# Attention stage on the Vector engine: the per-tile loop is re-ordered so that the residual and statistics work follows the next tile's evacuation

A Trainium2 kernel in raw Bass, reviewed for correctness before it was run.

## The reference

~~~python
import numpy as np
import jax
import jax.numpy as jnp
def _softmax(x, axis=-1):
    return jax.nn.softmax(x, axis=axis)
def _gelu(x):
    return jax.nn.gelu(x, approximate=True)
def _silu(x):
    return jax.nn.silu(x)
def _sigmoid(x):
    return jax.nn.sigmoid(x)
def _layernorm(x, axis=-1, eps=1e-05):
    m = jnp.mean(x, axis=axis, keepdims=True)
    v = jnp.var(x, axis=axis, keepdims=True)
    return (x - m) / jnp.sqrt(v + eps)
def _scatter_add(tgt, idx, src, axis=0):
    return tgt.at[idx].add(src)
def _segment_sum(src, seg, n):
    return jax.ops.segment_sum(src, seg, n)
kernel_name = 'mk_perceiver_d1_seqx_r4_918283'
def setup_inputs(seed: int=0):
    np.random.seed(seed)
    _w = jnp.asarray
    def _rec_inputs():
        import jax
        import jax.numpy as jnp
        _rk = jax.random.key(seed)
        x = 7.22e-05 + 1 * jax.random.normal(jax.random.fold_in(_rk, 1), (16, 64, 512), jnp.float32)
        _lenS = 64 - jax.random.randint(jax.random.fold_in(_rk, 7), (16,), 0, max(1, 64 // 4) + 1, jnp.int32)
        _lenS2 = 1601 - jax.random.randint(jax.random.fold_in(_rk, 8), (16,), 0, max(1, 1601 // 4) + 1, jnp.int32)
        _ctx_1024P = jax.random.normal(jax.random.fold_in(_rk, 11), (16, 16, 256), jnp.float32)
        _ctx_1024c = jax.random.dirichlet(jax.random.fold_in(_rk, 511), 0.3 * jnp.ones((16,), jnp.float32), (16, 1601))
        _ctx_1024t = jnp.einsum('bsk,bkd->bsd', _ctx_1024c, _ctx_1024P)
        _ctx_1024t = _ctx_1024t * jax.lax.rsqrt(jnp.mean(jnp.square(_ctx_1024t)) + 1e-12) * 0.953939
        ctx_1024 = -0.000673644 + 1.00013 * (_ctx_1024t + 0.3 * jax.random.normal(jax.random.fold_in(_rk, 611), (16, 1601, 256), jnp.float32))
        return (x, ctx_1024)
    x, ctx_1024 = _rec_inputs()
    def _L0_xattn_setup():
        import jax, jax.numpy as jnp
        import numpy as np
        B, S1, S2, DCA = (2, 512, 256, 16)
        QDIM, KDIM, H = (512, 256, 16)
        HD = QDIM // H
        SCALE = HD ** (-0.5)
        EPS = 1e-06
        DCA_WEIGHT = 1.0
        def _ln(t, w, b):
            m = jnp.mean(t, axis=-1, keepdims=True)
            v = jnp.var(t, axis=-1, keepdims=True)
            return (t - m) * jax.lax.rsqrt(v + EPS) * w + b
        def _attn(q, k, v):
            s = jnp.einsum('bhqd,bhkd->bhqk', q, k) * SCALE
            p = jax.nn.softmax(s, axis=-1)
            return jnp.einsum('bhqk,bhkd->bhqd', p, v)
        key = jax.random.key(seed)
        ks = jax.random.split(key, 8)
        w = lambda k, shape: jax.random.normal(k, shape, jnp.float32) * 0.02
        return {'x': jax.random.normal(ks[0], (B, S1, QDIM), jnp.float32), 'y': jax.random.normal(ks[1], (B, S2 + DCA, KDIM), jnp.float32), 'Wq': w(ks[2], (QDIM, QDIM)), 'bq': jnp.zeros((QDIM,), jnp.float32), 'Wk': w(ks[3], (KDIM, QDIM)), 'bk': jnp.zeros((QDIM,), jnp.float32), 'Wv': w(ks[4], (KDIM, QDIM)), 'bv': jnp.zeros((QDIM,), jnp.float32), 'Wkv_dca': w(ks[5], (KDIM, 2 * QDIM)), 'bkv_dca': jnp.zeros((2 * QDIM,), jnp.float32), 'qn_w': jnp.ones((HD,), jnp.float32), 'qn_b': jnp.zeros((HD,), jnp.float32), 'kn_w': jnp.ones((HD,), jnp.float32), 'kn_b': jnp.zeros((HD,), jnp.float32), 'kn_dca_w': jnp.ones((HD,), jnp.float32), 'kn_dca_b': jnp.zeros((HD,), jnp.float32), 'Wo': w(ks[6], (QDIM, QDIM)), 'bo': jnp.zeros((QDIM,), jnp.float32)}
    _L0_xattn_all = _L0_xattn_setup()
    _L0_xattn_in = {k: v for k, v in _L0_xattn_all.items() if k in ('Wq', 'bq', 'Wk', 'bk', 'Wv', 'bv', 'Wkv_dca', 'bkv_dca', 'qn_w', 'qn_b', 'kn_w', 'kn_b', 'kn_dca_w', 'kn_dca_b', 'Wo', 'bo')}
    del _L0_xattn_all
    def _L0_attn_setup():
        import jax, jax.numpy as jnp
        import numpy as np
        EPS = 1e-06
        ROPE_BASE = 10000.0
        def _rmsnorm(x, w):
            var = jnp.mean(x * x, axis=-1, keepdims=True)
            return x * jax.lax.rsqrt(var + EPS) * w
        def _rope(t):
            S, D = (t.shape[-2], t.shape[-1])
            inv_freq = 1.0 / ROPE_BASE ** (jnp.arange(0, D, 2, dtype=jnp.float32) / D)
            ang = jnp.arange(S, dtype=jnp.float32)[:, None] * inv_freq
            cos = jnp.concatenate([jnp.cos(ang), jnp.cos(ang)], axis=-1)
            sin = jnp.concatenate([jnp.sin(ang), jnp.sin(ang)], axis=-1)
            t1, t2 = jnp.split(t, 2, axis=-1)
            rot = jnp.concatenate([-t2, t1], axis=-1)
            return t * cos + rot * sin
        key = jax.random.key(seed)
        ks = jax.random.split(key, 9)
        B, S, H = (2, 512, 512)
        Hq, Hkv, D = (16, 4, 128)
        s = 0.02
        return {'x': jax.random.normal(ks[0], (B, S, H), jnp.float32), 'q_project': jax.random.normal(ks[1], (Hq * D, H), jnp.float32) * s, 'k_project': jax.random.normal(ks[2], (Hkv * D, H), jnp.float32) * s, 'v_project': jax.random.normal(ks[3], (Hkv * D, H), jnp.float32) * s, 'q_bias': jax.random.normal(ks[4], (Hq * D,), jnp.float32) * s, 'k_bias': jax.random.normal(ks[5], (Hkv * D,), jnp.float32) * s, 'v_bias': jax.random.normal(ks[6], (Hkv * D,), jnp.float32) * s, 'o_project': jax.random.normal(ks[7], (H, Hq * D), jnp.float32) * s, 'ln_weight': jnp.ones((H,), jnp.float32)}
    _L0_attn_all = _L0_attn_setup()
    _L0_attn_in = {k: v for k, v in _L0_attn_all.items() if k in ('q_project', 'k_project', 'v_project', 'q_bias', 'k_bias', 'v_bias', 'o_project', 'ln_weight')}
    del _L0_attn_all
    def _L0_ffn_setup():
        import jax, jax.numpy as jnp
        import numpy as np
        E = 8
        K = 2
        CAP = 128
        H = 512
        F = 2048
        key = jax.random.key(seed)
        ks = jax.random.split(key, 6)
        inp = {'hidden_states': jax.random.normal(ks[0], (2, 256, H), jnp.float32), 'router_w': jax.random.normal(ks[1], (E, H), jnp.float32) * (0.01 / np.sqrt(H)), 'w1': jax.random.normal(ks[2], (F, H), jnp.float32) * (1.0 / np.sqrt(H)), 'b1': jax.random.normal(ks[3], (F,), jnp.float32) * 0.01, 'w2': jax.random.normal(ks[4], (H, F), jnp.float32) * (1.0 / np.sqrt(F)), 'b2': jax.random.normal(ks[5], (H,), jnp.float32) * 0.01}
        return inp
    _L0_ffn_all = _L0_ffn_setup()
    _L0_ffn_in = {k: v for k, v in _L0_ffn_all.items() if k in ('router_w', 'w1', 'b1', 'w2', 'b2')}
    del _L0_ffn_all
    return {'x': x, 'ctx_1024': ctx_1024, 'L0_xattn_Wq': _L0_xattn_in['Wq'], 'L0_xattn_bq': _L0_xattn_in['bq'], 'L0_xattn_Wk': _L0_xattn_in['Wk'], 'L0_xattn_bk': _L0_xattn_in['bk'], 'L0_xattn_Wv': _L0_xattn_in['Wv'], 'L0_xattn_bv': _L0_xattn_in['bv'], 'L0_xattn_Wkv_dca': _L0_xattn_in['Wkv_dca'], 'L0_xattn_bkv_dca': _L0_xattn_in['bkv_dca'], 'L0_xattn_qn_w': _L0_xattn_in['qn_w'], 'L0_xattn_qn_b': _L0_xattn_in['qn_b'], 'L0_xattn_kn_w': _L0_xattn_in['kn_w'], 'L0_xattn_kn_b': _L0_xattn_in['kn_b'], 'L0_xattn_kn_dca_w': _L0_xattn_in['kn_dca_w'], 'L0_xattn_kn_dca_b': _L0_xattn_in['kn_dca_b'], 'L0_xattn_Wo': _L0_xattn_in['Wo'], 'L0_xattn_bo': _L0_xattn_in['bo'], 'L0_attn_q_project': _L0_attn_in['q_project'], 'L0_attn_k_project': _L0_attn_in['k_project'], 'L0_attn_v_project': _L0_attn_in['v_project'], 'L0_attn_q_bias': _L0_attn_in['q_bias'], 'L0_attn_k_bias': _L0_attn_in['k_bias'], 'L0_attn_v_bias': _L0_attn_in['v_bias'], 'L0_attn_o_project': _L0_attn_in['o_project'], 'L0_attn_ln_weight': _L0_attn_in['ln_weight'], 'L0_ffn_router_w': _L0_ffn_in['router_w'], 'L0_ffn_w1': _L0_ffn_in['w1'], 'L0_ffn_b1': _L0_ffn_in['b1'], 'L0_ffn_w2': _L0_ffn_in['w2'], 'L0_ffn_b2': _L0_ffn_in['b2']}
def reference(x, ctx_1024, L0_xattn_Wq, L0_xattn_bq, L0_xattn_Wk, L0_xattn_bk, L0_xattn_Wv, L0_xattn_bv, L0_xattn_Wkv_dca, L0_xattn_bkv_dca, L0_xattn_qn_w, L0_xattn_qn_b, L0_xattn_kn_w, L0_xattn_kn_b, L0_xattn_kn_dca_w, L0_xattn_kn_dca_b, L0_xattn_Wo, L0_xattn_bo, L0_attn_q_project, L0_attn_k_project, L0_attn_v_project, L0_attn_q_bias, L0_attn_k_bias, L0_attn_v_bias, L0_attn_o_project, L0_attn_ln_weight, L0_ffn_router_w, L0_ffn_w1, L0_ffn_b1, L0_ffn_w2, L0_ffn_b2):
    import jax
    import jax.numpy as jnp
    def _L0_xattn_ref(x, y, Wq, bq, Wk, bk, Wv, bv, Wkv_dca, bkv_dca, qn_w, qn_b, kn_w, kn_b, kn_dca_w, kn_dca_b, Wo, bo):
        import jax, jax.numpy as jnp
        import numpy as np
        B, S1, S2, DCA = (2, 512, 256, 16)
        QDIM, KDIM, H = (512, 256, 16)
        HD = QDIM // H
        SCALE = HD ** (-0.5)
        EPS = 1e-06
        DCA_WEIGHT = 1.0
        def _ln(t, w, b):
            m = jnp.mean(t, axis=-1, keepdims=True)
            v = jnp.var(t, axis=-1, keepdims=True)
            return (t - m) * jax.lax.rsqrt(v + EPS) * w + b
        def _attn(q, k, v):
            s = jnp.einsum('bhqd,bhkd->bhqk', q, k) * SCALE
            p = jax.nn.softmax(s, axis=-1)
            return jnp.einsum('bhqk,bhkd->bhqd', p, v)
        b, s1, _ = x.shape
        y_dca = y[:, -DCA:, :]
        y_main = y[:, :-DCA, :]
        kv_dca = (y_dca @ Wkv_dca + bkv_dca).reshape(b, DCA, 2, H, HD)
        k_dca = _ln(kv_dca[:, :, 0], kn_dca_w, kn_dca_b)
        v_dca = kv_dca[:, :, 1]
        s2 = y_main.shape[1]
        q = _ln((x @ Wq + bq).reshape(b, s1, H, HD), qn_w, qn_b)
        kv = jnp.concatenate([y_main @ Wk + bk, y_main @ Wv + bv], axis=-1)
        kv = kv.reshape(b, s2, H, 2 * HD)
        k = _ln(kv[..., :HD], kn_w, kn_b)
        v = kv[..., HD:]
        qT = q.transpose(0, 2, 1, 3)
        ctx = _attn(qT, k.transpose(0, 2, 1, 3), v.transpose(0, 2, 1, 3))
        ctx = ctx.transpose(0, 2, 1, 3).reshape(b, s1, QDIM)
        ctx_dca = _attn(qT, k_dca.transpose(0, 2, 1, 3), v_dca.transpose(0, 2, 1, 3))
        ctx_dca = ctx_dca.transpose(0, 2, 1, 3).reshape(b, s1, QDIM)
        ctx = ctx + DCA_WEIGHT * ctx_dca
        return ctx @ Wo + bo
    def _L0_attn_ref(x, q_project, k_project, v_project, q_bias, k_bias, v_bias, o_project, ln_weight):
        import jax, jax.numpy as jnp
        import numpy as np
        EPS = 1e-06
        ROPE_BASE = 10000.0
        def _rmsnorm(x, w):
            var = jnp.mean(x * x, axis=-1, keepdims=True)
            return x * jax.lax.rsqrt(var + EPS) * w
        def _rope(t):
            S, D = (t.shape[-2], t.shape[-1])
            inv_freq = 1.0 / ROPE_BASE ** (jnp.arange(0, D, 2, dtype=jnp.float32) / D)
            ang = jnp.arange(S, dtype=jnp.float32)[:, None] * inv_freq
            cos = jnp.concatenate([jnp.cos(ang), jnp.cos(ang)], axis=-1)
            sin = jnp.concatenate([jnp.sin(ang), jnp.sin(ang)], axis=-1)
            t1, t2 = jnp.split(t, 2, axis=-1)
            rot = jnp.concatenate([-t2, t1], axis=-1)
            return t * cos + rot * sin
        B, S, _ = x.shape
        Hq, Hkv, D = (16, 4, 128)
        rep = Hq // Hkv
        h = _rmsnorm(x, ln_weight)
        q = h @ q_project.T + q_bias
        k = h @ k_project.T + k_bias
        v = h @ v_project.T + v_bias
        q = q.reshape(B, S, Hq, D).transpose(0, 2, 1, 3)
        k = k.reshape(B, S, Hkv, D).transpose(0, 2, 1, 3)
        v = v.reshape(B, S, Hkv, D).transpose(0, 2, 1, 3)
        q = _rope(q)
        k = _rope(k)
        qg = q.reshape(B, Hkv, rep, S, D)
        scale = jnp.float32(1.0) / jnp.sqrt(jnp.float32(D))
        scores = jnp.einsum('bgrqd,bgkd->bgrqk', qg, k) * scale
        mask = jnp.where(jnp.tril(jnp.ones((S, S), bool)), 0.0, -jnp.inf).astype(scores.dtype)
        attn = jax.nn.softmax(scores + mask, axis=-1)
        out = jnp.einsum('bgrqk,bgkd->bgrqd', attn, v)
        out = out.reshape(B, Hq, S, D).transpose(0, 2, 1, 3).reshape(B, S, Hq * D)
        return out @ o_project.T
    def _L0_ffn_ref(hidden_states, router_w, w1, b1, w2, b2):
        import jax, jax.numpy as jnp
        import numpy as np
        E = 8
        K = 2
        CAP = 128
        H = 512
        F = 2048
        orig_shape = hidden_states.shape
        x = hidden_states.reshape(-1, H)
        N = x.shape[0]
        logits = x @ router_w.T
        probs = jax.nn.softmax(logits, axis=-1)
        top_p, top_i = jax.lax.top_k(probs, K)
        expert_flat = top_i.T.reshape(-1)
        probs_flat = top_p.T.reshape(-1)
        token_idx = jnp.tile(jnp.arange(N), K)
        onehot = (expert_flat[:, None] == jnp.arange(E)[None, :]).astype(jnp.int32)
        pos = jnp.take_along_axis(jnp.cumsum(onehot, axis=0), expert_flat[:, None], axis=1)[:, 0] - 1
        keep = pos < CAP
        dest = expert_flat * CAP + pos
        dest_m = jnp.where(keep, dest, E * CAP)
        buf = jnp.zeros((E * CAP, H), x.dtype).at[dest_m].set(x[token_idx], mode='drop')
        h = jax.nn.gelu(buf @ w1.T + b1, approximate=False) @ w2.T + b2
        gathered = jnp.where(keep[:, None], h[jnp.where(keep, dest, 0)], 0.0) * probs_flat[:, None]
        out = jnp.zeros_like(x).at[token_idx].add(gathered)
        return out.reshape(orig_shape)
    x = x + _L0_xattn_ref(_layernorm(x, axis=-1), ctx_1024, L0_xattn_Wq, L0_xattn_bq, L0_xattn_Wk, L0_xattn_bk, L0_xattn_Wv, L0_xattn_bv, L0_xattn_Wkv_dca, L0_xattn_bkv_dca, L0_xattn_qn_w, L0_xattn_qn_b, L0_xattn_kn_w, L0_xattn_kn_b, L0_xattn_kn_dca_w, L0_xattn_kn_dca_b, L0_xattn_Wo, L0_xattn_bo)
    x = x + _L0_attn_ref(_layernorm(x, axis=-1), L0_attn_q_project, L0_attn_k_project, L0_attn_v_project, L0_attn_q_bias, L0_attn_k_bias, L0_attn_v_bias, L0_attn_o_project, L0_attn_ln_weight)
    x = x + _L0_ffn_ref(_layernorm(x, axis=-1), L0_ffn_router_w, L0_ffn_w1, L0_ffn_b1, L0_ffn_w2, L0_ffn_b2)
    return x
_drawn_inputs = setup_inputs
def setup_inputs(seed=0):
    import zlib
    import numpy as np
    out = dict(_drawn_inputs(seed))
    spreads = {'L0_xattn_bq': (0.0, 0.517),
     'L0_xattn_bk': (0.0, 0.1),
     'L0_xattn_bv': (0.0, 0.1),
     'L0_xattn_bkv_dca': (0.0, 0.1),
     'L0_xattn_qn_w': (1.0, 0.6),
     'L0_xattn_qn_b': (0.0, 0.8),
     'L0_xattn_kn_w': (1.0, 0.6),
     'L0_xattn_kn_b': (0.0, 2.0),
     'L0_xattn_kn_dca_w': (1.0, 0.6),
     'L0_xattn_kn_dca_b': (0.0, 2.0),
     'L0_xattn_bo': (0.0, 0.1),
     'L0_attn_ln_weight': (1.0, 0.2)}
    factors = {'L0_attn_q_bias': 43.815, 'L0_attn_k_bias': 64.0, 'L0_ffn_b1': 64.0, 'L0_ffn_b2': 40.661}
    for name, (base, spread) in spreads.items():
        noise = np.random.default_rng([zlib.crc32(name.encode()), seed]).standard_normal(out[name].shape)
        drawn = base * np.exp(spread * noise) if base else spread * noise
        out[name] = jnp.asarray(drawn.astype(out[name].dtype))
    for name, factor in factors.items():
        out[name] = (out[name] * factor).astype(out[name].dtype)
    return out
~~~

## The kernel before

This version passed the check below.

Parts that the change does not touch are left out, as marked.

~~~python
from contextlib import ExitStack
import numpy as np
import concourse.bass as bass
from concourse import mybir
F32 = mybir.dt.float32
I32 = mybir.dt.int32
F32R = mybir.dt.float32r
ALU = mybir.AluOpType
ACT = mybir.ActivationFunctionType
AX = mybir.AxisListType
P = 128
B, S, H = 16, 64, 512
TOK = B * S
TILES = TOK // P
HC = H // P
KEYS, KD = 1601, 256
DCA = 16
MAIN = KEYS - DCA
XH, XD = 16, 32
KDC = KD // P
KT_FULL = MAIN // P
KTILES = KT_FULL + 1
DCA_AT = KT_FULL * P + 64
KCOLS = DCA_AT + DCA
LAST = KCOLS - KT_FULL * P
SCH = KCOLS // 4
MAIN3 = MAIN - 3 * SCH
XSCALE = float(XD) ** -0.5
HQ, HKV, D = 16, 4, 128
REP = HQ // HKV
SSCALE = float(1.0 / np.sqrt(np.float32(D)))
E, CAP, F = 8, 128, 2048
FC = F // P
LN_EPS, QK_EPS, RMS_EPS = 1e-5, 1e-6, 1e-6
MASKED = -1e30
PAIRS = 4
KTS = (KTILES + 1) // 2
STEPS = 2 * KTS
AHEAD = 3
CHUNKS = ((0, 8), (8, KTILES))
# ... lines 41 to 47 left out
def chain(eng, sem):
    count = [0]
    def link(instruction):
        count[0] += 1
        instruction.then_inc(sem, 1)
        eng.wait_ge(sem, count[0])
    return link
def stage_a(nc, qT, ident, a):
    with ExitStack() as ctx:
        def sb(name, shape):
            return ctx.enter_context(nc.sbuf_tensor(name, shape, F32))
        def sem(name):
            return ctx.enter_context(nc.semaphore(name))
# ... lines 61 to 69 left out
        stats = sb("stats_a", [P, TILES, 6])
        mv = sb("mv_a", [P, TILES, 2])
        r1 = sb("r1_a", [P, TILES])
        v1 = sb("v1_a", [P, TILES])
# ... lines 74 to 78 left out
        ps_t = [ctx.enter_context(nc.psum_tensor(f"a_t{i}", [P, H], F32)) for i in range(2)]
        ps_q = [ctx.enter_context(nc.psum_tensor(f"a_q{i}", [P, H], F32)) for i in range(2)]
# ... lines 81 to 93 left out
        def _(dve):
# ... lines 95 to 99 left out
            for t in range(TILES):
                link(v.bn_aggr(mv[:, t, :], stats[:, t, :]))
            link(v.tensor_scalar(v1[:, :], mv[:, :, 1], LN_EPS, None, ALU.add))
            rsqrt(link, v, v1[:, :], r1[:, :], t1[:, :])
            dve.wait_ge(s_w, 80)
# ... lines 105 to 107 left out
            for t in range(TILES):
                if t >= 2:
                    dve.wait_ge(xT_ready, t - 1)
                v.tensor_scalar(xn[:, t % 2, :], x[:, t, :], mv[:, t, 0:1], r1[:, t:t + 1],
                                ALU.subtract, ALU.mult).then_inc(xn_ready, 1)
                if t:
# ... lines 114 to 175 left out
def bank_uses(more):
# ... lines 177 to 180 left out
    for s in range(STEPS):
        if more:
            order += [("T", j) for j in range(KTS) if KEY_STEPS[j] == s]
        if s + AHEAD < STEPS:
            order.append(("P", s + AHEAD))
    return order
KEY_STEPS = tuple(KTS - 1 + max(j - 1, 0) for j in range(KTS))
PROLOGUE = [("K", m) for m in range(KTS)] + [("T", j) for j in range(KTS)]
def stage_b(nc, up, ident, a):
    with ExitStack() as ctx:
        def sb(name, shape, dt=F32):
            return ctx.enter_context(nc.sbuf_tensor(name, shape, dt))
        def sem(name):
            return ctx.enter_context(nc.semaphore(name))
        HW = 8 * XD
# ... lines 196 to 217 left out
        NV = KTILES * 8
        var, rst, ntmp = sb("var", [P, NV]), sb("rst", [P, NV]), sb("ntmp", [P, NV])
        ps_s = ctx.enter_context(nc.psum_tensor("ps_s", [P, 4, 512], F32))
        ps_w = [ctx.enter_context(nc.psum_tensor(f"ps_w{i}", [P, 512], F32)) for i in range(3)]
        ps_v = ctx.enter_context(nc.psum_tensor("ps_v", [P, 512], F32))
# ... lines 223 to 235 left out
        def units(body, fori):
            with fori(0, B - 1) as i:
                body(i * 2, 0, True)
                body(i * 2, 1, True)
            body(2 * (B - 1), 0, True)
            body(2 * (B - 1), 1, False)
        FULL, ENDING = bank_uses(True), bank_uses(False)
        IN_SLOT = [len(range(i, len(FULL), 3)) for i in range(3)]
        IN_PROLOGUE = [len(range(i, len(PROLOGUE), 3)) for i in range(3)]
        def use(U, kind, j, more=True):
            if U is None:
                n = PROLOGUE.index((kind, j))
                return n % 3, n // 3
            n = (FULL if more else ENDING).index((kind, j))
            bank = n % 3
            return bank, U * IN_SLOT[bank] + (IN_PROLOGUE[bank] + n // 3)
        def tiles_of(m):
            return range(2 * m, min(2 * m + 2, KTILES))
        def rows_of(t):
            return P if t < KT_FULL else LAST
        @block.sync
        def _(sp):
# ... lines 258 to 266 left out
            def queries(par, at):
                for i in range(4):
                    r, c = slice(32 * i, 32 * i + 32), slice(64 * (i % 2), 64 * (i % 2) + 64)
                    sp.dma_start(qb[r, :, i // 2, c], up[r, 2 * par:2 * par + 2, bass.ds(at, S)]).then_inc(s_q, 16)
            y0 = a["yT"][0:1, :, :, :].rearrange("b p c n -> p (b c) n")
            load(0, y0)
# ... lines 273 to 278 left out
            def slot(u0, par, more):
                U = u0 + par
                if not more:
                    return
                sp.wait_ge(qb_ready, U + 1)
                queries(1 - par, u0 * 32 + (S if par else 0))
                if isinstance(u0, int):
                    return
                b = u0 // 2 + 1
                yb = a["yT"][bass.ds(b, 1), :, :, :].rearrange("b p c n -> p (b c) n")
                if par == 0:
                    sp.wait_ge(y_split, u0 * 2 + 3)
                    load(0, yb)
                    load(1, yb)
                else:
# ... lines 294 to 297 left out
                    load(3, yb)
            units(slot, sp.Fori)
        @block.tensor
        def _(pe):
            def three(out, lhs, rhs, start, stop):
                (lh, ll), (rh, rl) = lhs, rhs
                nc.tensor.matmul(out, lh, rh, start=start, stop=False)
                nc.tensor.matmul(out, ll, rh, start=False, stop=False)
                return nc.tensor.matmul(out, lh, rl, start=False, stop=stop)
            def free(b, n):
                if not (isinstance(n, int) and n == 0):
# ... lines 309 to 343 left out
            def slot(u0, par, more):
                U = u0 + par
# ... lines 346 to 407 left out
                for s in range(STEPS):
# ... lines 409 to 412 left out
                    if s + AHEAD < STEPS:
                        turn(s + AHEAD)
            units(slot, pe.Fori)
        @block.vector
        def _(dve):
# ... lines 418 to 495 left out
            def slot(u0, par, more):
                U = u0 + par
# ... lines 498 to 511 left out
                def maxima(p):
                    done = lambda part: U * 3 * PAIRS + (3 * p + part)
                    dve.wait_ge(s_done, done(1))
                    v.tensor_reduce(nb[:, p, 0:1], ps_s[:, 0:2, 0:SCH], AX.XY, ALU.max, negate=True)
                    dve.wait_ge(s_done, done(2))
                    link(v.tensor_reduce(nb[:, p, 1:2], ps_s[:, 2, 0:SCH], AX.X, ALU.max, negate=True))
                    v.tensor_tensor(nb[:, p, 0:1], nb[:, p, 0:1], nb[:, p, 1:2], ALU.min)
                    dve.wait_ge(s_done, done(3))
                    v.tensor_reduce(nb[:, p, 2:3], ps_s[:, 3, 0:MAIN3], AX.X, ALU.max, negate=True)
                    link(v.tensor_reduce(nb[:, p, 3:4], ps_s[:, 3, DCA_AT - 3 * SCH:SCH], AX.X, ALU.max,
                                         negate=True))
                    v.tensor_scalar(nbs[:, p, 0:1], nb[:, p, 0:1], nb[:, p, 2:3], XSCALE, ALU.min, ALU.mult)
# ... lines 524 to 538 left out
                def context(g):
                    dve.wait_ge(pv_done, U * 2 + (g + 1))
                    gg = 2 * par + g
                    for i in range(4):
                        r = slice(32 * i, 32 * i + 32)
                        last = v.tensor_scalar(up[r, gg, bass.ds(u0 * 32, S)], ps_v[r, 64 * i:64 * i + 64],
                                               cols[r, 4 + gg:5 + gg], cols[r, 8 + gg:9 + gg], ALU.add, ALU.add)
                    last.then_inc(ctx_copied, 1)
# ... lines 547 to 600 left out
            LINKS = 3 * PAIRS + 3 + 11 + 1
            units(slot, dve.Fori)
        @block.scalar
        def _(act):
# ... lines 605 to 636 left out
            def slot(u0, par, more):
                U = u0 + par
# ... lines 639 to 692 left out
                for s in range(9, STEPS):
                    high(s)
                    if more and s - 7 < KTS:
                        keys_out(*use(U, "T", s - 7), U + 1, s - 7)
            units(slot, act.Fori)
        @block.gpsimd
        def _(pool):
# ... lines 700 to 728 left out
            def slot(u0, par, more):
                U = u0 + par
# ... lines 731 to 747 left out
                if more:
                    norm_and_low(U + 1)
            units(slot, pool.Fori)
def stage_c_norms(nc, x, ctxT, hT, ident, a):
    with ExitStack() as ctx:
        def sb(name, shape):
            return ctx.enter_context(nc.sbuf_tensor(name, shape, F32))
        def sem(name):
            return ctx.enter_context(nc.semaphore(name))
# ... lines 757 to 761 left out
        stats = sb("stats_c", [P, TILES, 6])
        mv = sb("mv_c", [P, TILES, 2])
        v1, r1, t1 = sb("v1_c", [P, TILES]), sb("r1_c", [P, TILES]), sb("t1_c", [P, TILES])
        ss, r2 = sb("ss_c", [P, TILES]), sb("r2_c", [P, TILES])
        ps_o = [ctx.enter_context(nc.psum_tensor(f"c_o{i}", [P, H], F32)) for i in range(2)]
        ps_t = [ctx.enter_context(nc.psum_tensor(f"c_t{i}", [P, H], F32)) for i in range(2)]
# ... lines 768 to 778 left out
        def _(pe):
            pe.wait_ge(s_w, 64)
            for t in range(TILES):
                if t >= 2:
                    pe.wait_ge(o_copied, t - 1)
                for g in range(HC):
                    last = nc.tensor.matmul(ps_o[t % 2][:, :], ctxT[:, g, t * P:(t + 1) * P], wo[:, g, :],
                                            start=g == 0, stop=g == HC - 1)
                last.then_inc(o_done, 1)
# ... lines 788 to 796 left out
        def _(dve):
# ... lines 798 to 800 left out
            for t in range(TILES):
                dve.wait_ge(o_done, t + 1)
                v.tensor_tensor(hs[:, 0, :], ps_o[t % 2][:, :], bo[:, :], ALU.add).then_inc(o_copied, 1)
                dve.wait_ge(o_copied, t + 1)
                link(v.tensor_tensor(x[:, t, :], x[:, t, :], hs[:, 0, :], ALU.add))
                link(v.bn_stats(stats[:, t, :], x[:, t, :]))
            for t in range(TILES):
                link(v.bn_aggr(mv[:, t, :], stats[:, t, :]))
            link(v.tensor_scalar(v1[:, :], mv[:, :, 1], LN_EPS, None, ALU.add))
            rsqrt(link, v, v1[:, :], r1[:, :], t1[:, :])
            for t in range(TILES):
                v.tensor_scalar(h[:, t, :], x[:, t, :], mv[:, t, 0:1], r1[:, t:t + 1],
                                ALU.subtract, ALU.mult).then_inc(h_ready, 1)
            dve.wait_ge(sq_done, TILES)
# ... lines 815 to 830 left out
def stage_c_project(nc, hT, qk, a):
    heads = HQ + HKV
    half = TOK // 2
    with ExitStack() as ctx:
        def sb(name, shape):
            return ctx.enter_context(nc.sbuf_tensor(name, shape, F32))
        def sem(name):
            return ctx.enter_context(nc.semaphore(name))
# ... lines 839 to 843 left out
        ps = [ctx.enter_context(nc.psum_tensor(f"cp{i}", [P, half], F32)) for i in range(2)]
# ... lines 845 to 887 left out
        def table(k):
            return rope[:, k:k + 1, :].broadcast_to([P, half // S, S])
        def by_batch(t):
            return t.rearrange("p (b s) -> p b s", s=S)
        @block.vector
        def _(dve):
# ... lines 894 to 920 left out
def stage_c_attend(nc, x, hT, qk, mv, ident, a):
    pairs = HQ // 2
    with ExitStack() as ctx:
        def sb(name, shape):
            return ctx.enter_context(nc.sbuf_tensor(name, shape, F32))
        def sem(name):
            return ctx.enter_context(nc.semaphore(name))
        wv = sb("wv", [P, HC, HKV * D])
        wot = sb("wot", [P, HQ, H])
        bv = sb("bv_c", [P, HKV])
        mask = sb("mask", [P, S])
        qs = sb("qs", [P, 2, HQ, S])
        hb = sb("hb", [P, HC, P])
        Vs = sb("Vs", [P, HKV * D])
        sc = sb("sc", [P, 2, pairs, S])
        pr = sb("pr", [P, pairs, 2, S])
        mx, sm = sb("mx", [P, 2, pairs]), sb("sm", [P, 2, pairs])
        pT = sb("pT", [P, pairs * P])
        aT = sb("aT", [P, HQ, P])
        xs, stats, mvs = sb("xs", [P, H]), sb("stats_ca", [P, 6]), sb("mvs", [P, 2])
        ps_s = [ctx.enter_context(nc.psum_tensor(f"ca_s{i}", [P, pairs, S], F32)) for i in range(2)]
        ps_v = ctx.enter_context(nc.psum_tensor("ca_v", [P, H], F32))
        ps_t = [ctx.enter_context(nc.psum_tensor(f"ca_t{i}", [P, H], F32)) for i in range(2)]
        ps_c = [ctx.enter_context(nc.psum_tensor(f"ca_c{i}", [P, 2, REP * S], F32)) for i in range(2)]
        ps_o = ctx.enter_context(nc.psum_tensor("ca_o", [P, H], F32))
        s_w, s_wo, x_added = sem("ca_w"), sem("ca_wo"), sem("x_added")
        q_staged, s_made, v_made, v_copied = sem("q_staged"), sem("s_made"), sem("v_made"), sem("v_copied")
        shifted, expd, p_ready, t_made = sem("shifted"), sem("expd"), sem("p_ready"), sem("t_made")
        t_act, t_dve, c_made, c_act, c_dve, o_made, soft = (
            sem("t_act"), sem("t_dve"), sem("c_made"), sem("c_act"), sem("c_dve"), sem("o_made"), sem("soft"))
        block = ctx.enter_context(nc.Block())
        def tiles(body, fori):
            with fori(0, TILES - 1) as i:
                body(i, True)
            body(TILES - 1, False)
        @block.sync
        def _(sp):
            sp.dma_start(wv[:, :, :], a["wv"]).then_inc(s_w, 16)
            sp.dma_start(bv[:, :], a["bv_c"]).then_inc(s_w, 16)
            sp.dma_start(mask[:, :], a["mask"]).then_inc(s_w, 16)
            sp.dma_start(wot[:, :, :], a["wot"]).then_inc(s_wo, 16)
        @block.tensor
        def _(pe):
            def scores(i, par):
                pe.wait_ge(q_staged, i * 3 + (par + 1))
                for j in range(pairs):
                    last = nc.tensor.matmul(ps_s[par][:, j, :], qs[:, par, 2 * j:2 * j + 2, :],
                                            qk[:, HQ + j // 2, bass.ds(i * P + par * S, S)], start=True, stop=True)
                last.then_inc(s_made, 1)
            def values(i):
                pe.wait_ge(q_staged, i * 3 + 3)
                for c in range(HC):
                    last = nc.tensor.matmul(ps_v[:, :], hb[:, c, :], wv[:, c, :], start=c == 0, stop=c == HC - 1)
                last.then_inc(v_made, 1)
            def attend(i, par):
                b = slice(par * S, (par + 1) * S)
                for kv in range(HKV):
                    last = nc.tensor.matmul(ps_c[kv // 2][:, kv % 2, :], Vs[b, kv * D:(kv + 1) * D],
                                            pT[b, kv * REP * S:(kv + 1) * REP * S], start=True, stop=True)
                last.then_inc(c_made, 1)
            pe.wait_ge(s_w, 48)
            scores(0, 0)
            scores(0, 1)
            values(0)
            pe.wait_ge(s_wo, 16)
            def tile(i, more):
                pe.wait_ge(p_ready, i * 2 + 2)
                for j in range(pairs):
                    last = nc.tensor.transpose(ps_t[j // 4][:, (j % 4) * P:(j % 4 + 1) * P], pr[:, j, :, :],
                                               ident[:, :])
                last.then_inc(t_made, 1)
                if more:
                    scores(i + 1, 0)
                pe.wait_ge(v_copied, i + 1)
                pe.wait_ge(t_act, i + 1)
                pe.wait_ge(t_dve, i + 1)
                attend(i, 0)
                if more:
                    scores(i + 1, 1)
                pe.wait_ge(c_act, i * 2 + 1)
                pe.wait_ge(c_dve, i * 2 + 1)
                attend(i, 1)
                if more:
                    values(i + 1)
                pe.wait_ge(c_act, i * 2 + 2)
                pe.wait_ge(c_dve, i * 2 + 2)
                for h in range(HQ):
                    last = nc.tensor.matmul(ps_o[:, :], aT[:, h, :], wot[:, h, :], start=h == 0, stop=h == HQ - 1)
                last.then_inc(o_made, 1)
            tiles(tile, pe.Fori)
        @block.scalar
        def _(act):
            s = nc.scalar
            def stage(i):
                for par in range(2):
                    s.activation(qs[:, par, :, :], qk[:, 0:HQ, bass.ds(i * P + par * S, S)],
                                 ACT.Copy).then_inc(q_staged, 1)
                s.activation(hb[:, :, :], hT[:, :, bass.ds(i * P, P)], ACT.Copy).then_inc(q_staged, 1)
            def values_and_exps(i):
                act.wait_ge(v_made, i + 1)
                s.activation(Vs[:, :], ps_v[:, :], ACT.Copy).then_inc(v_copied, 1)
                for par in range(2):
                    act.wait_ge(shifted, i * 2 + (par + 1))
                    s.activation(pr[:, :, par, :], sc[:, par, :, :], ACT.Exp, scale=SSCALE).then_inc(expd, 1)
            stage(0)
            act.wait_ge(s_w, 48)
            values_and_exps(0)
            def tile(i, more):
                if more:
                    act.wait_ge(v_copied, i + 1)
                    stage(i + 1)
                act.wait_ge(t_made, i + 1)
                s.activation(pT[:, 0:H], ps_t[0][:, :], ACT.Copy).then_inc(t_act, 1)
                for par in range(2):
                    act.wait_ge(c_made, i * 2 + (par + 1))
                    for kv in range(2):
                        last = s.activation(aT[:, kv * REP:(kv + 1) * REP, par * S:(par + 1) * S],
                                            ps_c[0][:, kv, :].rearrange("p (h q) -> p h q", q=S), ACT.Identity,
                                            bias=bv[:, kv:kv + 1])
                    last.then_inc(c_act, 1)
                if more:
                    values_and_exps(i + 1)
            tiles(tile, act.Fori)
        @block.vector
        def _(dve):
            v = nc.vector
            LINKS = 8
            made, base = [0], [0]
            def link(instruction):
                made[0] += 1
                instruction.then_inc(soft, 1)
                dve.wait_ge(soft, base[0] + made[0])
            def softmax(i):
                made[0], base[0] = 0, i * LINKS
                for par in range(2):
                    dve.wait_ge(s_made, i * 2 + (par + 1))
                    m = mask[:, :].rearrange("p (o s) -> p o s", o=1).broadcast_to([P, pairs, S])
                    link(v.tensor_tensor(sc[:, par, :, :], ps_s[par][:, :, :], m, ALU.add))
                    link(v.tensor_reduce(mx[:, par, :], sc[:, par, :, :], AX.X, ALU.max))
                    top = mx[:, par, :].rearrange("p (j o) -> p j o", o=1).broadcast_to([P, pairs, S])
                    v.tensor_tensor(sc[:, par, :, :], sc[:, par, :, :], top, ALU.subtract).then_inc(shifted, 1)
                for par in range(2):
                    dve.wait_ge(expd, i * 2 + (par + 1))
                    link(v.tensor_reduce(sm[:, par, :], pr[:, :, par, :], AX.X, ALU.add))
                    link(v.reciprocal(sm[:, par, :], sm[:, par, :]))
                    inv = sm[:, par, :].rearrange("p (j o) -> p j o", o=1).broadcast_to([P, pairs, S])
                    v.tensor_tensor(pr[:, :, par, :], pr[:, :, par, :], inv, ALU.mult).then_inc(p_ready, 1)
                assert made[0] == LINKS, made
            dve.wait_ge(s_w, 48)
            softmax(0)
            def tile(i, more):
                dve.wait_ge(t_made, i + 1)
                v.tensor_copy(pT[:, H:2 * H], ps_t[1][:, :]).then_inc(t_dve, 1)
                for par in range(2):
                    dve.wait_ge(c_made, i * 2 + (par + 1))
                    for kv in range(2, HKV):
                        last = v.tensor_scalar(aT[:, kv * REP:(kv + 1) * REP, par * S:(par + 1) * S],
                                               ps_c[1][:, kv - 2, :].rearrange("p (h q) -> p h q", q=S),
                                               bv[:, kv:kv + 1], None, ALU.add)
                    last.then_inc(c_dve, 1)
                if more:
                    softmax(i + 1)
                dve.wait_ge(o_made, i + 1)
                xt = x[:, bass.ds(i, 1), :].rearrange("p o n -> p (o n)")
                v.tensor_tensor(xs[:, :], ps_o[:, :], xt, ALU.add).then_inc(x_added, 1)
                dve.wait_ge(x_added, i * 3 + 1)
                v.tensor_tensor(xt[:, 0:H // 2], ps_o[:, 0:H // 2], xt[:, 0:H // 2], ALU.add)
                v.bn_stats(stats[:, :], xs[:, :]).then_inc(x_added, 1)
                dve.wait_ge(x_added, i * 3 + 2)
                v.tensor_tensor(xt[:, H // 2:H], ps_o[:, H // 2:H], xt[:, H // 2:H], ALU.add)
                v.bn_aggr(mvs[:, :], stats[:, :]).then_inc(x_added, 1)
                dve.wait_ge(x_added, i * 3 + 3)
                v.tensor_tensor(mv[:, bass.ds(i, 1), :].rearrange("p o n -> p (o n)"), mvs[:, :], mvs[:, :], ALU.max)
            tiles(tile, dve.Fori)
def stage_d(nc, x, xT, mv, ident, a, out):
    with ExitStack() as ctx:
        def sb(name, shape, dt=F32):
            return ctx.enter_context(nc.sbuf_tensor(name, shape, dt))
        def sem(name):
            return ctx.enter_context(nc.semaphore(name))
        TE = TILES * E
        half = TOK // 2
        STEPS_F = 2 * FC
        HT = TILES // 2
        w1 = sb("w1", [P, 2, HC, 2 * P])
        w2 = sb("w2", [P, FC, H])
        w1h, w1l = sb("w1h", [P, HC, F], F32R), sb("w1l", [P, HC, F], F32R)
        w2h, w2l = sb("w2h", [P, 2, H], F32R), sb("w2l", [P, 2, H], F32R)
        xTh, xTl = sb("xTh", [P, HC, TOK], F32R), sb("xTl", [P, HC, TOK], F32R)
        b1 = sb("b1", [P, FC])
        b2 = sb("b2", [P, H])
        rw = sb("rw", [P, HC, E])
        tri = sb("tri", [P, 2, P])
        iota = sb("iota", [P, 2, E])
        xf = sb("xf", [P, 2, H])
        hf = sb("hf", [P, 2, half])
        hh, hl = sb("hh", [P, 2, half], F32R), sb("hl", [P, 2, half], F32R)
        v1, r1, t1 = sb("v1_d", [P, TILES]), sb("r1_d", [P, TILES]), sb("t1_d", [P, TILES])
        pp, cand = sb("pp", [P, TILES, E]), sb("cand", [P, TILES, E])
        oh = sb("oh", [P, 2, TILES, E])
        top, pick = sb("top", [P, 2, TILES]), sb("pick", [P, TILES])
        cum, off = sb("cum", [P, 2, TILES, E]), sb("off", [P, 2 * TILES, E])
        tot = sb("tot", [P, 2 * TILES, E])
        room, wt = sb("room", [P, 2, TILES]), sb("wt", [P, TILES])
        y = sb("y", [P, 2, H])
        ps_t = [ctx.enter_context(nc.psum_tensor(f"d_t{i}", [P, H], F32)) for i in range(2)]
        ps_r = ps_t[0][:, 0:TE].rearrange("p (t e) -> p t e", e=E)
        ps_c = ps_t[1][:, 0:4 * TE].rearrange("p (k n) -> p k n", k=2)
        ps_f = [ctx.enter_context(nc.psum_tensor(f"d_f{i}", [P, half], F32)) for i in range(2)]
        ps_y = [ctx.enter_context(nc.psum_tensor(f"d_y{i}", [P, H], F32)) for i in range(HT)]
        s_w, s_ch = sem("d_w"), sem("d_chain")
        s_w1, s_w2 = [sem(f"d_w1{i}") for i in range(2)], [sem(f"d_w2{i}") for i in range(4)]
        xf_ready, xT_done, xTh_ready, xTl_ready, logits, r_shift, r_exp = (
            sem("xf_ready"), sem("d_xT_done"), sem("xTh_ready"), sem("xTl_ready"), sem("logits"), sem("r_shift"),
            sem("r_exp"))
        w1h_ready, w1l_ready, w2h_ready, w2l_ready = (
            sem("w1h_ready"), sem("w1l_ready"), sem("w2h_ready"), sem("w2l_ready"))
        chosen, counted, f_made, hf_ready, hh_ready, hl_ready, y_step, y_read, y_ready, s_out = (
            sem("chosen"), sem("counted"), sem("f_made"), sem("hf_ready"), sem("hh_ready"), sem("hl_ready"),
            sem("y_step"), sem("y_read"), sem("y_ready"), sem("s_out"))
        block = ctx.enter_context(nc.Block())
        @block.sync
        def _(sp):
            def load_w1(i):
                sp.dma_start(w1[:, i % 2, :, :], a["w1"][:, :, 2 * i * P:2 * (i + 1) * P]).then_inc(s_w1[i % 2], 16)
            load_w1(0)
            load_w1(1)
            for dst, name in ((b1, "b1"), (b2, "b2"), (rw, "rw"), (tri, "tri"), (iota, "iota")):
                sp.dma_start(dst[tuple([slice(None)] * len(dst.shape))], a[name]).then_inc(s_w, 16)
            for i in range(4):
                fs = slice(i * FC // 4, (i + 1) * FC // 4)
                sp.dma_start(w2[:, fs, :], a["w2"][:, fs, :]).then_inc(s_w2[i], 16)
            for i in range(2, FC // 2):
                sp.wait_ge(w1l_ready, 2 * (i - 1))
                load_w1(i)
            for t in range(TILES):
                sp.wait_ge(y_ready, t + 1)
                sp.dma_start(out[t, :, :], x[:, t, :]).then_inc(s_out, 16)
            sp.wait_ge(s_out, 16 * TILES)
        @block.vector
        def _(dve):
            v = nc.vector
            link = chain(dve, s_ch)
            link(v.tensor_scalar(v1[:, :], mv[:, :, 1], LN_EPS, None, ALU.add))
            rsqrt(link, v, v1[:, :], r1[:, :], t1[:, :])
            def low(t):
                dve.wait_ge(xTh_ready, t + 1)
                at = slice(t * P, (t + 1) * P)
                v.tensor_tensor(xTl[:, :, at], ps_t[t % 2][:, :].rearrange("p (c n) -> p c n", n=P),
                                xTh[:, :, at].bitcast(F32), ALU.subtract).then_inc(xTl_ready, 1)
            for t in range(TILES):
                if t >= 2:
                    dve.wait_ge(xT_done, t - 1)
                v.tensor_scalar(xf[:, t % 2, :], x[:, t, :], mv[:, t, 0:1], r1[:, t:t + 1],
                                ALU.subtract, ALU.mult).then_inc(xf_ready, 1)
                if t:
                    low(t - 1)
            low(TILES - 1)
            def over_e(s_):
                return s_.rearrange("p (t o) -> p t o", o=1).broadcast_to([P, TILES, E])
            def experts(k):
                return iota[:, k:k + 1, :].broadcast_to([P, TILES, E])
            dve.wait_ge(s_w, 80)
            dve.wait_ge(logits, 1)
            link(v.tensor_reduce(pick[:, :], ps_r[:, :, :], AX.X, ALU.max))
            v.tensor_tensor(pp[:, :, :], ps_r[:, :, :], over_e(pick[:, :]), ALU.subtract).then_inc(r_shift, 1)
            dve.wait_ge(r_exp, 1)
            link(v.tensor_reduce(pick[:, :], pp[:, :, :], AX.X, ALU.add))
            link(v.reciprocal(pick[:, :], pick[:, :]))
            link(v.tensor_tensor(pp[:, :, :], pp[:, :, :], over_e(pick[:, :]), ALU.mult))
            for k in range(2):
                link(v.tensor_reduce(top[:, k, :], pp[:, :, :], AX.X, ALU.max))
                link(v.tensor_tensor(cand[:, :, :], pp[:, :, :], over_e(top[:, k, :]), ALU.is_equal))
                link(v.tensor_scalar(cand[:, :, :], cand[:, :, :], -100.0, None, ALU.mult))
                link(v.tensor_tensor(cand[:, :, :], cand[:, :, :], experts(1), ALU.add))
                link(v.tensor_reduce(pick[:, :], cand[:, :, :], AX.X, ALU.min))
                link(v.tensor_tensor(oh[:, k, :, :], over_e(pick[:, :]), experts(0), ALU.is_equal))
                if k == 0:
                    link(v.tensor_scalar(cand[:, :, :], oh[:, 0, :, :], -2.0, None, ALU.mult))
                    link(v.tensor_tensor(pp[:, :, :], pp[:, :, :], cand[:, :, :], ALU.add))
            v.memset(off[:, 0, :], 0.0).then_inc(chosen, 1)
            dve.wait_ge(counted, 1)
            link(v.tensor_copy(tot[:, :, :].rearrange("p n e -> p (n e)"), ps_c[:, 1, :]))
            for n in range(1, 2 * TILES):
                link(v.tensor_tensor(off[:, n, :], off[:, n - 1, :], tot[:, n - 1, :], ALU.add))
            flat = cum[:, :, :, :].rearrange("p k t e -> p (k t e)")
            link(v.tensor_tensor(flat, ps_c[:, 0, :], off[:, :, :].rearrange("p n e -> p (n e)"), ALU.add))
            link(v.tensor_tensor(flat, flat, oh[:, :, :, :].rearrange("p k t e -> p (k t e)"), ALU.mult))
            link(v.tensor_reduce(room[:, :, :].rearrange("p k t -> p (k t)"),
                                 cum[:, :, :, :].rearrange("p k t e -> p (k t) e"), AX.X, ALU.add))
            link(v.tensor_scalar(room[:, :, :], room[:, :, :], float(CAP), None, ALU.is_le))
            link(v.tensor_tensor(room[:, :, :], room[:, :, :], top[:, :, :], ALU.mult))
            link(v.tensor_tensor(wt[:, :], room[:, 0, :], room[:, 1, :], ALU.add))
            for t in range(TILES):
                dve.wait_ge(y_step, (t // HT + 1) * FC)
                v.tensor_tensor(y[:, t % 2, :], ps_y[t % HT][:, :], b2[:, :], ALU.add).then_inc(y_read, 1)
                dve.wait_ge(y_read, t + 1)
                v.scalar_tensor_tensor(x[:, t, :], y[:, t % 2, :], wt[:, t:t + 1], x[:, t, :],
                                       ALU.mult, ALU.add).then_inc(y_ready, 1)
        @block.scalar
        def _(act):
            s = nc.scalar
            def w1_high(f):
                act.wait_ge(s_w1[f // 2 % 2], 16 * (f // 4 + 1))
                s.activation(w1h[:, :, f * P:(f + 1) * P], w1[:, f // 2 % 2, :, f % 2 * P:(f % 2 + 1) * P],
                             ACT.Copy).then_inc(w1h_ready, 1)
            def w2_high(n):
                if n < FC and n % (FC // 4) == 0:
                    act.wait_ge(s_w2[n // (FC // 4)], 16)
                if n >= 2:
                    act.wait_ge(y_step, n - 1)
                s.activation(w2h[:, n % 2, :], w2[:, n % FC, :], ACT.Copy).then_inc(w2h_ready, 1)
            for f in range(2):
                w1_high(f)
            for t in range(TILES):
                act.wait_ge(xT_done, t + 1)
                src = ps_t[t % 2][:, :].rearrange("p (c n) -> p c n", n=P)
                s.activation(xT[:, :, t * P:(t + 1) * P], src, ACT.Copy)
                s.activation(xTh[:, :, t * P:(t + 1) * P], src, ACT.Copy).then_inc(xTh_ready, 1)
# ... lines 1240 to 1279 left out
        def _(pe):
            def three(out, lhs, rhs, start, stop):
                (lh, ll), (rh, rl) = lhs, rhs
                nc.tensor.matmul(out, lh, rh, start=start, stop=False)
                nc.tensor.matmul(out, ll, rh, start=False, stop=False)
                return nc.tensor.matmul(out, lh, rl, start=False, stop=stop)
            for t in range(TILES):
                pe.wait_ge(xf_ready, t + 1)
# ... lines 1288 to 1321 left out
            COUNT_STEP = 6
# ... lines 1323 to 1334 left out
def perceiver_layer(nc, a, out):
    with ExitStack() as ctx:
        def sb(name, shape):
            return ctx.enter_context(nc.sbuf_tensor(name, shape, F32))
# ... lines 1339 to 1342 left out
        x = sb("x_sb", [P, TILES, H])
        mv = sb("mv_out", [P, TILES, 2])
        with nc.sbuf_tensor("up2", [P, HC, TOK], F32) as up2:
            stage_c_norms(nc, x, up, up2, ident, a)
            with nc.sbuf_tensor("qk", [P, HQ + HKV, TOK], F32) as qk:
                stage_c_project(nc, up2, qk, a)
                stage_c_attend(nc, x, up2, qk, mv, ident, a)
        stage_d(nc, x, up, mv, ident, a, out)
def laid_out(i):
    n = {k.removeprefix("L0_"): np.asarray(v) for k, v in i.items()}
# ... lines 1353 to 1364 left out
    o["qnw"] = np.tile(x["xattn_qn_w"], rep)[:, None]
    o["qnb"] = np.tile(x["xattn_qn_b"], rep)[:, None]
# ... lines 1367 to 1374 left out
    norms = [np.tile(x["xattn_" + k], rep)[:, None] for k in ("kn_w", "kn_b", "kn_dca_w", "kn_dca_b")]
# ... lines 1376 to 1400 left out
    o["iota"] = np.broadcast_to(np.stack([e, e + 100]), (P, 2, E))
    return {k: np.ascontiguousarray(v) for k, v in o.items()}
def kernel(**inputs):
    import concourse.bacc as bacc
    from concourse.bass_utils import run_bass_kernel_spmd
    nc = bacc.Bacc("TRN2", target_bir_lowering=False, num_devices=1)
    arrays = {f"in_{k}": v for k, v in laid_out(inputs).items()}
    a = {k.removeprefix("in_"): nc.dram_tensor(k, v.shape, mybir.dt.from_np(v.dtype), kind="ExternalInput").ap()
         for k, v in arrays.items()}
    out = nc.dram_tensor("out", (TILES, P, H), F32, kind="ExternalOutput").ap()
    perceiver_layer(nc, a, out)
    r = run_bass_kernel_spmd(nc, [arrays], core_ids=[0])
    return r.results[0]["out"].reshape(B, S, H)
~~~

## The change

The change software-pipelines the Vector engine's share of `stage_c_attend`. The per-tile work is split into `evacuate`, `add` and `finish`, and `finish(i)` runs after `evacuate(i + 1)`, so the Tensor engine gets `pT` and `aT` for the next tile sooner. The output projection is read from PSUM once, into `xs`. The residual written back to `x` is then copied from `xs` instead of being summed a second time from `ps_o`.

~~~diff
--- before.py
+++ after.py
@@ -1065,11 +1065,9 @@
                     link(v.reciprocal(sm[:, par, :], sm[:, par, :]))
                     inv = sm[:, par, :].rearrange("p (j o) -> p j o", o=1).broadcast_to([P, pairs, S])
                     v.tensor_tensor(pr[:, :, par, :], pr[:, :, par, :], inv, ALU.mult).then_inc(p_ready, 1)
                 assert made[0] == LINKS, made
-            dve.wait_ge(s_w, 48)
-            softmax(0)
-            def tile(i, more):
+            def evacuate(i):
                 dve.wait_ge(t_made, i + 1)
                 v.tensor_copy(pT[:, H:2 * H], ps_t[1][:, :]).then_inc(t_dve, 1)
                 for par in range(2):
                     dve.wait_ge(c_made, i * 2 + (par + 1))
@@ -1077,22 +1075,33 @@
                         last = v.tensor_scalar(aT[:, kv * REP:(kv + 1) * REP, par * S:(par + 1) * S],
                                                ps_c[1][:, kv - 2, :].rearrange("p (h q) -> p h q", q=S),
                                                bv[:, kv:kv + 1], None, ALU.add)
                     last.then_inc(c_dve, 1)
-                if more:
-                    softmax(i + 1)
+            def tile_of(t, i):
+                return t[:, bass.ds(i, 1), :].rearrange("p o n -> p (o n)")
+            def add(i):
                 dve.wait_ge(o_made, i + 1)
-                xt = x[:, bass.ds(i, 1), :].rearrange("p o n -> p (o n)")
-                v.tensor_tensor(xs[:, :], ps_o[:, :], xt, ALU.add).then_inc(x_added, 1)
+                v.tensor_tensor(xs[:, :], ps_o[:, :], tile_of(x, i), ALU.add).then_inc(x_added, 1)
+            def finish(i):
+                xt = tile_of(x, i)
                 dve.wait_ge(x_added, i * 3 + 1)
-                v.tensor_tensor(xt[:, 0:H // 2], ps_o[:, 0:H // 2], xt[:, 0:H // 2], ALU.add)
+                v.tensor_tensor(xt[:, 0:H // 2], xs[:, 0:H // 2], xs[:, 0:H // 2], ALU.max)
                 v.bn_stats(stats[:, :], xs[:, :]).then_inc(x_added, 1)
                 dve.wait_ge(x_added, i * 3 + 2)
-                v.tensor_tensor(xt[:, H // 2:H], ps_o[:, H // 2:H], xt[:, H // 2:H], ALU.add)
+                v.tensor_tensor(xt[:, H // 2:H], xs[:, H // 2:H], xs[:, H // 2:H], ALU.max)
                 v.bn_aggr(mvs[:, :], stats[:, :]).then_inc(x_added, 1)
                 dve.wait_ge(x_added, i * 3 + 3)
-                v.tensor_tensor(mv[:, bass.ds(i, 1), :].rearrange("p o n -> p (o n)"), mvs[:, :], mvs[:, :], ALU.max)
-            tiles(tile, dve.Fori)
+                v.tensor_tensor(tile_of(mv, i), mvs[:, :], mvs[:, :], ALU.max)
+            dve.wait_ge(s_w, 48)
+            softmax(0)
+            evacuate(0)
+            with dve.Fori(0, TILES - 1) as i:
+                softmax(i + 1)
+                add(i)
+                evacuate(i + 1)
+                finish(i)
+            add(TILES - 1)
+            finish(TILES - 1)
 def stage_d(nc, x, xT, mv, ident, a, out):
     with ExitStack() as ctx:
         def sb(name, shape, dt=F32):
             return ctx.enter_context(nc.sbuf_tensor(name, shape, dt))
~~~

## The check

The check is the build for the chip, then a run in the instruction-level simulator with its race detector on. The run must end, and the outputs must be finite and agree with the reference within bounds. The ways it can end:

A. it passes
B. a data race: two accesses to the same memory (SBUF, PSUM or DRAM) that nothing orders, a PSUM bank conflict among them
C. a semaphore race: a wait that different increments can meet, or an increment or clear that is not ordered with a wait and can change what the wait sees
D. deadlock or hang: instructions wait on each other for ever, whether the build finds the cycle, the simulator stops, or the run times out
E. NaN or inf turns up in an output or on the way
F. wrong values: finite, but they differ from the reference by more than the check allows
G. a read of memory that was never written or still holds another tile's data, or an access out of bounds
H. the build refuses the kernel: no space, an operand or instruction that the hardware rules do not allow, or a check of the builder such as low-precision accumulation
I. the chip stops the program with an error

## The review, before the run

**Order on the Vector engine.** The old sequence was evacuate(i), softmax(i+1), add(i), finish(i), evacuate(i+1). The new one differs only in that finish(i) and evacuate(i+1) change places. The prologue is softmax(0) and evacuate(0), the loop makes 7 trips (`TILES` is 8), and the tail is add(7) and finish(7). Each part runs eight times.

**`ps_o` (least trusted place).** PE writes it for tile i+1 once the Vector engine has passed evacuate(i+1), and `finish(i)` no longer stands in between.
- The only reader is now the instruction in `add(i)`, issued before `evacuate(i + 1)`.
- PE's matmuls into `ps_o` for tile i+1 follow `pe.wait_ge(c_dve, i * 2 + 2)` with i+1 in place of i. That needs the last `c_dve` of evacuate(i+1), a later instruction on the same in-order engine.
- The kernel that passed already relies on a later Vector instruction's increment to cover earlier ones. In the `kv` loop only `last` increments `c_dve`, yet the first `tensor_scalar` also reads `ps_c[1]` and writes `aT`.
- Had `finish` still read `ps_o`, this would be a race. Both half-row instructions now take `xs` twice, so it is closed.

**`xs`.** It has one buffer, written by add(i) and read by finish(i).
- Read after write: `dve.wait_ge(x_added, i * 3 + 1)` opens `finish`.
- Reuse: add(i+1) comes after finish(i). The second-half copy is followed by `bn_aggr`, whose increment is awaited at `i * 3 + 3`. This also holds at the tail, where add(7) directly follows finish(6).

**`x_added`.** Add gives 3i+1, `bn_stats` 3i+2 and `bn_aggr` 3i+3. add(i+1) never precedes finish(i), so each value has a single source. The total is 24. Only this engine increments it or waits on it.

**`x` and `mv`.** add(i) reads the row and finish(i) overwrites it after the 3i+1 wait. The two halves are disjoint. The last `mv` write has no increment, as before, and the block ends behind it. `stats` and `mvs` keep their old waits.

**`pT`, `aT`, `ps_t`, `ps_c`.** Evacuate still waits for `t_made` i+1 and `c_made` 2i+1 and 2i+2. PE's earlier reads of `pT` and `aT` precede those increments in PE order. evacuate(i+1) also follows the `o_made` wait of add(i), so the output matmuls of tile i have finished with `aT`.

**Deadlock, traced for tiles 0 and 1.**
- evacuate(0) gives `t_dve` 1 and `c_dve` 1 and 2. PE then issues scores(1,1), values(1) and the output matmuls, so `o_made` reaches 1.
- softmax(1) needs `s_made` 3 and 4 and `expd` 3 and 4. PE and ACT supply these in tile 0 without waiting for add or finish.
- `p_ready` 4 then releases PE's tile 1, and `t_made` 2 releases evacuate(1).
- finish waits only on this engine's own increments, so it adds no edge to any cycle.
- At the end `c_dve` is 16, `o_made` is 8 and `p_ready` is 16, which match PE's and the Vector engine's last waits.

**Softmax links.** There are 8 links per call and `base` is `i * LINKS`. The loop traces one softmax call, at i+1, as before.

**PSUM banks.** `ps_s` takes 2, `ps_v` 1, `ps_t` 2, `ps_c` 2 and `ps_o` 1, which is 8. During add(i) PE may be writing `ps_t` for tile i+1, and that is a different bank.

**Build rules.** Both inputs of the new `max` are the same SBUF tile from partition 0, so they share a quadrant. That avoids the hang in the Trainium skill's "VectorE: DVE Perf Modes" page. The form already existed for `mvs`. Dynamic slices through `tile_of`, and waits on expressions of i+1, have precedents in the old code.

**Numerics.** `max(xs, xs)` returns `xs`. This equals the old second sum of the same fp32 operands, so the values do not change. `xs` is fully written before it is read.

Chances: A 95%, B 2%, C 0.5%, D 0.7%, E 0.2%, F 0.6%, G 0.3%, H 0.6%, I 0.1%.

Forecast: A

## The result

The version passed the check.

## Why

The Vector engine's order is now softmax(i+1), add(i), evacuate(i+1), finish(i). The old order had finish(i) before evacuate(i+1). Whatever finish(i) touches must therefore survive what evacuate(i+1) releases.

**`ps_o`.** This is the riskiest place. The last `c_dve` increment of evacuate(i+1) brings the count to 2i+4. PE's `pe.wait_ge(c_dve, i * 2 + 2)`, taken for tile i+1, asks for exactly that. Once the ACT half is also done, PE starts overwriting `ps_o`.
- The only remaining read of tile i's `ps_o` is `v.tensor_tensor(xs[:, :], ps_o[:, :], tile_of(x, i), ALU.add)`. It comes before `evacuate(i + 1)` on the same in-order engine.
- Nothing waits on that read's own increment before evacuate(i+1). The order rests on the engine completing in order, and the race detector accepted it.
- If `finish` had kept `ps_o[:, 0:H // 2]` as an operand, that read would follow the increment that frees the bank. Nothing would order it against PE's next matmuls. Calling evacuate(i+1) before add(i) would break it in the same way (neither run).

**`xs`.** It is a single buffer that now stays live across evacuate(i+1).
- `dve.wait_ge(x_added, i * 3 + 1)` orders the write before finish's reads.
- add(i+1), the next writer, comes after finish(i). The wait at `i * 3 + 3` is met by `bn_aggr`, which is issued after both half-row copies and after `bn_stats`.
- Placing add(i+1) before finish(i) would overwrite the row before it was stored. It would also let add(i+1) supply a count that finish(i) expects from `bn_stats` (not run).

**`x`.** finish(i) writes the first half of the row, and the second likewise, with `v.tensor_tensor(xt[:, 0:H // 2], xs[:, 0:H // 2], xs[:, 0:H // 2], ALU.max)`, which is a copy. `xs` already holds `ps_o` plus the old row, so an `add` of `xs` and `xt` left here would count the residual twice. The wait at 3i+1 keeps this write behind add's read of the same row.

**Counts.** evacuate runs once in the prologue and seven times in the loop. add and finish run seven times in the loop and once in the tail. softmax runs once plus seven times. That gives `t_dve` 8, `c_dve` 16, `p_ready` 16 and `x_added` 24. The last waits elsewhere are `t_dve` 8, `c_dve` 16 and `p_ready` 16.

**No cycle.** add(i) stands before evacuate(i+1) and waits for `o_made` i+1. PE gives that increment at the end of tile i, needing from the Vector engine nothing later than evacuate(i), and from ACT nothing later than the second `c_act` of its tile i. finish waits only for this engine's own increments. Tile i's `values(i + 1)` and `scores(i + 1, ...)` feed softmax(i+1) without waiting for add(i) or finish(i).

**Not settled.** The pass shows that the simulator's race detector found no fault in this version's order and that its values agree within the check's bounds. No variant with a part left out was run, so the slips above come from reading. Nothing shown measures whether the Tensor engine gets its operands sooner.

## On a chip

A simulator pass leaves open whether, on a chip, the un-awaited read of `ps_o` in `add` is always over before the later `c_dve` increment lets PE write the same bank. The Trainium skill's "PSUM — Partial Sum Buffer" page calls the Vector queue strict FIFO and says updates attached to engine instructions fire on completion. It also says a PE write beside a Vector read in one bank and quadrant raises an error, but no chip run or timing of this kernel is shown.

## The review in hindsight

The forecast was right. The deciding step was "Had `finish` still read `ps_o`, this would be a race. Both half-row instructions now take `xs` twice, so it is closed." It tied the reordering to the one change that makes it legal. The bullets before it had followed the release from evacuate(i+1) through `c_dve` to PE's next write.

The review also named what that order rests on, a later Vector increment covering an earlier read. It found a precedent in the `kv` loop of the version that had passed. That backed the step with code that had already passed the detector.

One detail is loose. The review says evacuate(0) gives `c_dve` 1 and 2 and that PE "then issues scores(1,1), values(1)". In PE's code `scores(i + 1, 1)` comes before `attend(i, 1)`, and `values(i + 1)` comes before the wait for the second `c_dve`. The second increment needs `attend(0, 1)`, so those two are not behind it. The conclusion stands, because PE's true order gives softmax(1) its inputs no later.

## What to carry to other kernels

When work on one engine is moved past an instruction that frees a buffer for another engine, list every read and write left behind that increment and check that none touches the freed buffer. Here both half-row reads of `ps_o` in `finish` became reads of `xs`, and with them left as they were the move would have been a race. A single buffer that carries a value across the moved section also needs its next writer checked. The Trainium skill's "VectorE: DVE Perf Modes" page says that the engine's DRAIN does not make a read after a write on the same Vector engine safe, so keep such waits when splitting a sequence.
